# A change to a kernel

A Trainium2 kernel in raw Bass. Each change is traced through the code before it is run; then its result is given, and at the end why.

## The inputs

From the reference program:

~~~python
kernel_name = 'mk_cond_seq_d2_seqx_r4_13ce27'
~~~

The reference program's inputs, by name, type and shape:

~~~text
x: float32 [16, 256, 256]
cond_1024: float32 [16, 256]
mask_BxSxSx11_ik0: int32 [16, 256, 256, 11]
L0_cond_W_self: float32 [256, 512]
L0_cond_b_self: float32 [256]
L0_cond_w_bias: float32 [11]
L0_cond_b_bias: float32 []
L0_cond_Wq: float32 [2, 256, 256]
L0_cond_bq: float32 [2, 256]
L0_cond_Wk: float32 [2, 256, 256]
L0_cond_bk: float32 [2, 256]
L0_cond_Wout: float32 [2, 16, 16, 256]
L0_cond_bout: float32 [2, 256]
L1_cond_mat_qkv_w: float32 [768, 256]
L1_cond_q_bias: float32 [256]
L1_cond_v_bias: float32 [256]
L1_cond_scale_mul: float32 [1, 16, 1, 1]
L1_cond_proj_w: float32 [256, 256]
L1_cond_proj_b: float32 [256]
L1_cond_ada_w: float32 [1536, 256]
L1_cond_ada_b: float32 [1536]
L1_cond_fc1_w: float32 [1024, 256]
L1_cond_fc1_b: float32 [1024]
L1_cond_fc2_w: float32 [256, 1024]
L1_cond_fc2_b: float32 [256]
~~~

## The kernel

This version passes the check below. Parts that the changes do not touch are left out, as marked.

~~~python
from contextlib import ExitStack
import concourse.bass as bass
from concourse import mybir
from concourse.alu_op_type import AluOpType as ALU
F32 = mybir.dt.float32
BF16 = mybir.dt.bfloat16
I32 = mybir.dt.int32
ACT = mybir.ActivationFunctionType
AX_X = mybir.AxisListType.X
P = 128
B, N, F = 16, 256, 256
T = N // P
C2 = F // P
H, HD = 16, 16
HT = P // HD
M, L = 20, 11
G4 = 4 * M
# ... lines 18 to 23 left out
SLOT = 16
NSLOT = 6
KROWS = NSLOT * SLOT
Q_PARTS = (0, 0, 0, 1, 1, 2)
K_PARTS = (0, 1, 2, 0, 1, 0)
def ge(eng, sem, value):
    if not isinstance(value, int) or value > 0:
        eng.wait_ge(sem, value)
# ... lines 32 to 43 left out
def following(f):
    return None if f is None or (isinstance(f, int) and f == B - 1) else f + 1
def build(nc, t):
    with ExitStack() as top:
        def alloc(scope, name, shape, dt=F32):
            return scope.enter_context(nc.sbuf_tensor(name, shape, dt))
        def sems(scope, *names):
            return [scope.enter_context(nc.semaphore(n)) for n in names]
# ... lines 52 to 59 left out
        head_of_row = alloc(top, "head_of_row", [P, HT])
# ... lines 61 to 71 left out
        late_weights, = sems(top, "late_weights")
        LATE = 9 * 16
        with ExitStack() as graph:
# ... lines 75 to 83 left out
            k_all = alloc(graph, "k_all", [P, 2 * C2, B * M])
            v_all = alloc(graph, "v_all", [P, 2 * C2, B * M])
            with ExitStack() as setup:
# ... lines 87 to 96 left out
                x20 = alloc(setup, "x20", [P, C2, B * M])
                nz20 = alloc(setup, "nz20", [P, B * M])
                cond20 = alloc(setup, "cond20", [P, C2, B * M])
                feat20 = alloc(setup, "feat20", [P, C2, B * M])
                scale_in = alloc(setup, "scale_in", [P, H])
                (consts_set, first_in, ada_in, kv_in, small_in, exp_made, sig_made, silu_made, cond_mm,
                 cond_out, sum20_mm, nz_made, cond20_made, feat20_mm, feat20_made, kv_mm, kv_out,
                 ada_mm, ada_out, chain) = sems(
# ... lines 105 to 109 left out
                def _(sp):
# ... lines 111 to 113 left out
                    for k in range(C2):
                        sp.dma_start(x20[:, k, :].rearrange("p (b m) -> p b m", m=M),
                                     t["xT"][k * P:(k + 1) * P, :].rearrange("p (b n) -> p b n", b=B)[:, :, 0:M]
# ... lines 117 to 124 left out
                def _(pool):
# ... lines 126 to 134 left out
                    nc.gpsimd.affine_select(out=head_of_row[:], in_=head_of_row[:], compare_op=ALU.is_ge, fill=0.0,
                                            base=0, pattern=[[-HD, HT]], channel_multiplier=1).then_inc(chain, 1)
                    pool.wait_ge(chain, 3)
                    nc.gpsimd.affine_select(out=head_of_row[:], in_=head_of_row[:], compare_op=ALU.is_ge, fill=0.0,
                                            base=HD - 1, pattern=[[HD, HT]], channel_multiplier=-1).then_inc(consts_set, 1)
# ... lines 140 to 142 left out
                def _(act):
# ... lines 144 to 161 left out
                    for c in range(2 * C2):
                        act.wait_ge(kv_mm, 2 * c + 1)
                        nc.scalar.activation(k_all[:, c, :], ps[:, 4, 0:B * M], ACT.Identity,
                                             bias=b_k[:, c // C2, c % C2:c % C2 + 1]).then_inc(kv_out, 1)
                        act.wait_ge(kv_mm, 2 * c + 2)
                        nc.scalar.activation(v_all[:, c, :], ps[:, 5, 0:B * M], ACT.Copy).then_inc(kv_out, 1)
                @block.vector
                def _(dve):
# ... lines 170 to 173 left out
                    nc.vector.tensor_scalar(b_q[:], b_q[:], float(HD) ** -0.5, None, ALU.mult).then_inc(chain, 1)
# ... lines 175 to 180 left out
                    nc.vector.tensor_tensor(silu[:], condT[:], sig[:], ALU.mult).then_inc(silu_made, 1)
# ... lines 182 to 184 left out
                    nc.vector.tensor_scalar(nz20[:], ps[:, 1, 0:B * M], 0.0, None, ALU.not_equal).then_inc(nz_made, 1)
                    dve.wait_ge(nz_made, 1)
                    dve.wait_ge(cond_out, 1)
                    for k in range(C2):
                        nc.vector.tensor_tensor(cond20[:, k, :].rearrange("p (b m) -> p b m", m=M),
                                                nz20[:].rearrange("p (b m) -> p b m", m=M),
                                                q_cond[:, k, :].unsqueeze(2).broadcast_to([P, B, M]), ALU.mult).then_inc(cond20_made, 1)
                    dve.wait_ge(cond20_made, C2)
                    dve.wait_ge(feat20_mm, 1)
                    for k in range(C2):
                        nc.vector.scalar_tensor_tensor(out=feat20[:, k, :], in0=ps[:, 2 + k, 0:B * M], scalar=b_self[:, k:k + 1],
# ... lines 196 to 202 left out
                def _(pe):
# ... lines 204 to 210 left out
                    for k in range(C2):
                        mm = nc.tensor.matmul(ps[:, 1, 0:B * M], ones[:], x20[:, k, :], start=(k == 0), stop=(k == C2 - 1))
                    mm.then_inc(sum20_mm, 1)
                    for f in range(C2):
                        for k in range(C2):
                            mm = nc.tensor.matmul(ps[:, 2 + f, 0:B * M], w_x[:, k, f * P:(f + 1) * P], x20[:, k, :],
# ... lines 217 to 227 left out
                    for c in range(2 * C2):
                        d, f = c // C2, c % C2
                        for bank, w in ((4, w_k), (5, w_o)):
                            ge(pe, kv_out, 2 * c + bank - 5)
                            for k in range(C2):
                                mm = nc.tensor.matmul(ps[:, bank, 0:B * M], w[:, d, k, f * P:(f + 1) * P], feat20[:, k, :],
                                                      start=(k == 0), stop=(k == C2 - 1))
                            mm.then_inc(kv_mm, 1)
            graph_block(nc, graph, t, alloc, sems, ps, dict(
                x_res=x_res, ident=ident, ones=ones, head_of_row=head_of_row, w_x=w_x, w_q=w_q, b_self=b_self, b_q=b_q,
                b_out_sum=b_out_sum, w_label=w_label, b_label=b_label, q_cond=q_cond, k_all=k_all, v_all=v_all))
        with ExitStack() as attention:
            attention_block(nc, attention, t, alloc, sems, ps, dict(
                x_res=x_res, ident=ident, ident_b=ident_b, neg_half=neg_half, ln_eps=ln_eps, zero=zero, w_qkv=w_qkv, w_proj=w_proj, ada=ada,
                bias_qk=bias_qk, b_v=b_v, b_proj=b_proj, head_scale=head_scale, late_weights=late_weights, LATE=LATE))
        with ExitStack() as ffn:
            ffn_block(nc, ffn, t, alloc, sems, ps, dict(
# ... lines 245 to 247 left out
def graph_block(nc, scope, t, alloc, sems, ps, g):
    x_res, ident, ones, head_of_row = g["x_res"], g["ident"], g["ones"], g["head_of_row"]
    w_x, w_q, b_self, b_q, b_out_sum = g["w_x"], g["w_q"], g["b_self"], g["b_q"], g["b_out_sum"]
    w_label, b_label, q_cond, k_all, v_all = g["w_label"], g["b_label"], g["q_cond"], g["k_all"], g["v_all"]
    E2 = T * 2 * M
# ... lines 253 to 255 left out
    weighted = alloc(scope, "weighted", [P, E2 * L])
    count = alloc(scope, "count", [P, E2])
    no_edge = alloc(scope, "no_edge", [P, E2])
    label_bias = alloc(scope, "label_bias", [P, E2])
    edge_bias = alloc(scope, "edge_bias", [P, 2, T, 2, M])
    nz = alloc(scope, "nz", [P, N])
    cond = alloc(scope, "cond", [P, C2, N])
    qT = alloc(scope, "qT", [P, 2, 2, C2, N])
    k_blocks = alloc(scope, "k_blocks", [P, 2, 2 * C2, HT, M])
    v_masked = alloc(scope, "v_masked", [P, 2 * C2, HT, M])
    v_blocks = alloc(scope, "v_blocks", [G4, 2, H // 2, 64])
    scores = alloc(scope, "scores", [P, 2, 2, T, H, M])
    row_max = alloc(scope, "row_max", [P, 2, T, H])
    total = alloc(scope, "row_sum", [P, 2, T, H])
    inverse = alloc(scope, "row_inverse", [P, 2, T, H])
    weightT = alloc(scope, "weightT", [G4, 2, T, 4, P])
    outT = alloc(scope, "outT", [P, C2, N])
    xT_in, x_arrived, adj_in = (sems(scope, f"{n}_even", f"{n}_odd") for n in ("xT_in", "x_in_arrived", "adj_in"))
    (sums_mm, nz_made, cond_made, feat_mm, feat_out, q_mm, q_out, kb_made, vm_made, vt_mm,
     vb_made, cnt_made, lab_w, lab_made, neg_made, edge_made, aff_mm, aff_out, max_made, shifted, exp_made,
     sum_made, rec_made, norm_made, wT_mm, wT_out, pv_mm, outT_made, out_mm, x_made) = sems(
        scope, "sums_mm", "nz_made_g", "cond_made", "feat_mm", "feat_out", "q_mm", "q_out",
        "kb_made", "vm_made", "vt_mm", "vb_made", "cnt_made", "lab_w", "lab_made", "neg_made", "edge_made",
        "aff_mm", "aff_out", "max_made", "shifted", "exp_made_g", "sum_made", "rec_made", "norm_made", "wT_mm", "wT_out",
        "pv_mm", "outT_made", "out_mm", "x_made")
    block = scope.enter_context(nc.Block())
    def feat_at(b):
        return x_res[:, bass.ds(b * T, T), :]
    @block.sync
    def _(sp):
        def turn(f, b, c, par):
            if f is not None:
                ge(sp, feat_mm, f - 1)
                sp.dma_start(xT[:, par], t["xT"][:, bass.ds(f * N, N)].rearrange("(k p) n -> p k n", p=P)).then_inc(xT_in[par], 16)
                ge(sp, lab_w, f - 1)
                ge(sp, cnt_made, f - 1)
                sp.dma_start(adj[:, par].rearrange("p (t e) -> p t e", t=T),
                             t["adj"][bass.ds(f * N, N), :].rearrange("(t p) e -> p t e", p=P)).then_inc(adj_in[par], 16)
            if b is not None:
                ge(sp, x_made, b - 1)
                sp.dma_start(x_in[:, 1 - par], t["x"][bass.ds(b * N, N), :].rearrange("(t p) f -> p t f", p=P)
                             ).then_inc(x_arrived[1 - par], 16)
        turns(turn, sp, 3)
    @block.gpsimd
    def _(pool):
        own = head_of_row[:].unsqueeze(2).broadcast_to([P, HT, M])
        def shift(b, par, d):
            pool.wait_ge(max_made, 2 * b + d + 1)
            nc.gpsimd.tensor_tensor(scores[:, par, d], scores[:, par, d], row_max[:, d].unsqueeze(3).broadcast_to([P, T, H, M]),
                                    ALU.subtract).then_inc(shifted, 1)
        def normalise(b, par, d):
            pool.wait_ge(rec_made, 2 * b + d + 1)
            nc.gpsimd.tensor_tensor(scores[:, par, d], scores[:, par, d], inverse[:, d].unsqueeze(3).broadcast_to([P, T, H, M]),
# ... lines 309 to 318 stand in the diff
                for k in range(2 * C2):
                    nc.gpsimd.tensor_tensor(k_blocks[:, par, k], k_all[:, k, bass.ds(f * M, M)].unsqueeze(1).broadcast_to([P, HT, M]),
# ... lines 321 to 326 stand in the diff
    @block.scalar
    def _(act):
        def exponentials(b, par, d):
            act.wait_ge(shifted, 2 * b + d + 1)
            nc.scalar.activation(scores[:, par, d], scores[:, par, d], ACT.Exp).then_inc(exp_made, 1)
        def take_queries(f, par, d):
            act.wait_ge(q_mm, 2 * f + d + 1)
            for k in range(C2):
                nc.scalar.activation(qT[:, par, d, k, :], halves(ps, 2 + d)[:, k, :], ACT.Identity,
                                     bias=b_q[:, d, k:k + 1], scale=float(HD) ** -0.5).then_inc(q_out, 1)
        def take_weights(c, d):
            act.wait_ge(wT_mm, 2 * c + d + 1)
            ge(act, pv_mm, c)
            nc.scalar.activation(weightT[:, d], ps[0:G4, 6:8, :].rearrange("p t (c n) -> p t c n", c=4),
                                 ACT.Copy).then_inc(wT_out, 1)
        def turn(f, b, c, par):
            if f is not None:
                act.wait_ge(nz_made, f + 1)
                ge(act, feat_out, f)
                for k in range(C2):
                    nc.scalar.activation(cond[:, k, :], nz[:], ACT.Identity, bias=b_self[:, k:k + 1],
                                         scale=q_cond[:, k, bass.ds(f, 1)]).then_inc(cond_made, 1)
            if c is not None:
                take_weights(c, 0)
                take_weights(c, 1)
            if f is not None:
                take_queries(f, par, 0)
            if b is not None:
                exponentials(b, 1 - par, 0)
                act.wait_ge(vt_mm, 2 * b + 2)
                ge(act, pv_mm, b - 1)
                nc.scalar.activation(v_blocks[:, 1 - par], ps[0:G4, 0, :].rearrange("p (c v) -> p c v", v=64),
                                     ACT.Copy).then_inc(vb_made, 1)
                exponentials(b, 1 - par, 1)
            if f is not None:
                ge(act, aff_mm, 2 * (f - 1))
                take_queries(f, par, 1)
        turns(turn, act, 3)
    @block.vector
    def _(dve):
        def raw_scores(b, par, d):
            dve.wait_ge(edge_made, b + 1)
            dve.wait_ge(aff_mm, 2 * b + d + 1)
            ge(dve, wT_mm, 2 * (b - 2) + d + 1)
            for tt in range(T):
                nc.vector.tensor_tensor(
                    scores[:, par, d, tt], ps[:, 4 + tt, 0:H * M].rearrange("p (h m) -> p h m", m=M),
                    edge_bias[:, par, tt, d, :].unsqueeze(1).broadcast_to([P, H, M]), ALU.add).then_inc(aff_out, 1)
            dve.wait_ge(aff_out, T * (2 * b + d + 1))
            nc.vector.tensor_reduce(row_max[:, d], scores[:, par, d], AX_X, ALU.max).then_inc(max_made, 1)
        def nonzero(f):
            dve.wait_ge(sums_mm, f + 1)
            ge(dve, cond_made, C2 * f)
# ... lines 380 to 384 left out
        def label_products(f, par):
# ... lines 386 to 388 left out
            nc.vector.tensor_tensor(weighted[:].rearrange("p (e l) -> p e l", l=L), edges,
                                    w_label[:].unsqueeze(1).broadcast_to([P, E2, L]), ALU.mult).then_inc(lab_w, 1)
        def label_sums(f, par):
            dve.wait_ge(cnt_made, f + 1)
            nc.vector.tensor_scalar(no_edge[:], count[:], 0.0, NEG, ALU.is_le, ALU.mult).then_inc(neg_made, 1)
# ... lines 394 to 412 left out
        def residual(c, par):
# ... lines 414 to 416 left out
            nc.vector.scalar_tensor_tensor(
                out=x_res[:, bass.ds(c * T, T), :].rearrange("p t f -> p (t f)"), in0=ps[:, 0, :], scalar=0.0,
# ... lines 419 to 443 left out
    def _(pe):
        def raw_scores(b, par, d):
# ... lines 446 to 448 left out
            if d == 0:
                pe.wait_ge(nz_made, B if following(b) is None else b + 2)
                pe.wait_ge(vm_made, 2 * C2 * (b + 1))
                ge(pe, x_made, b - 1)
            else:
                pe.wait_ge(vt_mm, 2 * b + 1)
            for tt in range(T):
                for k in range(C2):
                    mm = nc.tensor.matmul(ps[:, 4 + tt, k * HT * M:(k + 1) * HT * M], qT[:, par, d, k, tt * P:(tt + 1) * P],
# ... lines 458 to 480 left out
        def values_transposed(b, j):
            for k in range(2 * C2):
                o = (2 * k + j) * 64
                mm = nc.tensor.transpose(ps[0:G4, 0, o:o + 64],
                                         v_masked[64 * j:64 * j + 64, k, 4 * j:4 * j + 4].rearrange("p h m -> p (h m)"),
                                         ident[64 * j:64 * j + 64, 64 * j:64 * j + 64])
            mm.then_inc(vt_mm, 1)
# ... lines 488 to 528 left out
                values_transposed(b, 1)
            if c is not None:
                output_channels(c, par, B if f is None else f + 1)
            if f is not None:
                queries(f, 1)
            if c is not None:
                output_tokens(c, B if b is None else b + 1)
        turns(turn, pe, 3)
def norm_stats(nc, x_res, b, stats, stats_made):
    for tt in range(T):
        nc.vector.bn_stats(stats[:, tt, :], x_res[:, bass.ds(b * T + tt, 1), :].rearrange("p a f -> p (a f)")).then_inc(stats_made, 1)
def norm_moments(nc, stats, mean_var, mv_made):
    for tt in range(T):
        nc.vector.bn_aggr(mean_var[:, tt, :], stats[:, tt, :]).then_inc(mv_made, 1)
def norm_root(pool, nc, b, mean_var, g, var_eps, rstd, mv_made, eps_made, rstd_made):
    pool.wait_ge(mv_made, T * (b + 1))
    nc.gpsimd.tensor_tensor(var_eps[:], mean_var[:, :, 1], g["ln_eps"][:], ALU.add).then_inc(eps_made, 1)
    pool.wait_ge(eps_made, b + 1)
    nc.gpsimd.tensor_tensor(rstd[:], var_eps[:], g["neg_half"][:], ALU.pow).then_inc(rstd_made, 1)
def attention_block(nc, scope, t, alloc, sems, ps, g):
    x_res, ident, ident_b = g["x_res"], g["ident"], g["ident_b"]
    w_qkv, w_proj, ada, bias_qk = g["w_qkv"], g["w_proj"], g["ada"], g["bias_qk"]
    b_v, b_proj, head_scale = g["b_v"], g["b_proj"], g["head_scale"]
    HH = T * 2 * H
    parts_dram = nc.dram_tensor("parts_dram", (2, HT, 3, HD, C2 * N), BF16, kind="Internal").ap()
    stats = alloc(scope, "stats", [P, T, 6])
    mean_var = alloc(scope, "mean_var", [P, T, 2])
    var_eps = alloc(scope, "var_eps", [P, T])
    rstd = alloc(scope, "rstd", [P, T])
    x_hat = alloc(scope, "x_hat", [P, T, F])
    x1T = alloc(scope, "x1T", [P, 2, C2, N])
    qk = alloc(scope, "qk", [P, T, 2 * F])
    squares = alloc(scope, "squares", [P, T, 2 * F])
    sum_sq = alloc(scope, "sum_sq", [P, HH])
    minus_half = alloc(scope, "minus_half", [P, HH])
    root = [alloc(scope, f"root{i}", [P, HH]) for i in range(2)]
    root_sq = alloc(scope, "root_sq", [P, HH])
    root_err = alloc(scope, "root_err", [P, HH])
    qkn = alloc(scope, "qkn", [P, T, 2 * F])
    parts = alloc(scope, "parts", [P, 2, 3, C2 * N], BF16)
    rest = alloc(scope, "rest", [P, 2, C2 * N])
    q_stack = alloc(scope, "q_stack", [KROWS + 1, 2, H, N], BF16)
    k_stack = alloc(scope, "k_stack", [KROWS + 1, 2, H, N], BF16)
    v_ones = alloc(scope, "v_ones", [P, 2, T, H, 2 * HD])
    neg_max = alloc(scope, "neg_max", [P, T, H], BF16)
    neg_maxT = alloc(scope, "neg_maxT", [HT, 2, N], BF16)
    probsT = alloc(scope, "probsT", [P, 4, 1024])
    o_sumsT = alloc(scope, "o_sumsT", [P, 2, 2 * N])
    denom = alloc(scope, "denom", [P, T, H])
    o_tok = alloc(scope, "o_tok", [P, T, F])
    oT = alloc(scope, "oT", [P, C2, N])
    projT = alloc(scope, "projT", [P, C2, N])
    b_gated = alloc(scope, "b_gated", [P, C2, B])
    (stats_made, mv_made, eps_made, rstd_made, xhat_made, xt_mm, x1_out, qk_mm, qk_out, v_mm, v_out, sq_made, ss_made,
     root_step, qkn_made, qkt_mm, high_made, rest_made, mid_made, low_made, parts_out, stack_in, s_mm, max_made, m_mm, m_out,
     m_low_in, m_high_in, st_mm, exp_made, pv_mm, os_out, otok_mm, den_made, otok_made, ot_mm, ot_out, proj_mm, proj_out,
     res_mm, res_made, consts, gated_bias) = sems(
        scope, "stats_made", "mv_made", "eps_made", "rstd_made", "xhat_made", "xt_mm", "x1_out", "qk_mm", "qk_out", "v_mm",
        "v_out", "sq_made", "ss_made", "root_step", "qkn_made", "qkt_mm", "high_made", "rest_made", "mid_made", "low_made",
        "parts_out", "stack_in", "s_mm", "max_made_a", "m_mm", "m_out", "m_low_in", "m_high_in", "st_mm", "exp_made_a",
        "pv_mm_a", "os_out", "otok_mm", "den_made", "otok_made", "ot_mm", "ot_out", "proj_mm", "proj_out", "res_mm",
        "res_made", "consts", "gated_bias")
    m_row_in = (m_low_in, m_high_in)
    block = scope.enter_context(nc.Block())
    SLOTS = 10
    ROW_GROUPS = 16
    FIRST = (0, 0, 0, 0, 0, 2, 3, 6, 8, 11, 14)
    def groups(b, s):
        return () if b is None else range(FIRST[s], FIRST[s + 1])
    def late_groups(c, s):
        return range(FIRST[SLOTS] + s, FIRST[SLOTS] + s + 1) if c is not None and FIRST[SLOTS] + s < ROW_GROUPS else ()
    def group_bank(n):
        return 3 + (n if n < 10 else n + 1) % 3
    def maxima_bank(i):
        return 3 + (10, 17)[i] % 3
    @block.sync
    def _(sp):
        def max_row(b, par, i):
            sp.wait_ge(m_out, 2 * b + i + 1)
            sp.dma_start(q_stack[KROWS:KROWS + 1, par, HT * i:HT * (i + 1)], neg_maxT[:, i, :]).then_inc(m_row_in[i], 16)
        def turn(f, b, c, d, par):
            if c is not None:
                max_row(c, par, 1)
            if f is not None:
                ge(sp, stack_in, f * (9 * 16))
                for part, made in enumerate((high_made, mid_made, low_made)):
                    for w in range(2):
                        sp.wait_ge(made, 2 * f + w + 1)
                        sp.dma_start(parts_dram[w, :, part], parts[:, w, part]).then_inc(parts_out, 16)
            if b is not None:
                max_row(b, 1 - par, 0)
            if f is not None:
                sp.wait_ge(parts_out, 6 * 16 * (f + 1))
                ge(sp, st_mm, f * 8 - 8)
                def rows(stack, at, n):
                    return stack[at * SLOT:(at + n) * SLOT, par].rearrange("p (h c) n -> p h (c n)", c=C2)
                def whole(w, part, n):
                    return parts_dram[w, :, part:part + n].rearrange("h a d x -> (a d) h x")
                for slot, part in enumerate(Q_PARTS):
                    sp.dma_start(rows(q_stack, slot, 1), whole(0, part, 1)).then_inc(stack_in, 16)
                for slot, n in ((0, 3), (3, 2), (5, 1)):
                    sp.dma_start(rows(k_stack, slot, n), whole(1, 0, n)).then_inc(stack_in, 16)
# ... lines 631 to 641 stand in the diff
                norm_root(pool, nc, ahead, mean_var, g, var_eps, rstd, mv_made, eps_made, rstd_made)
            if f is not None:
                for w in range(2):
                    pool.wait_ge(mid_made, 2 * f + w + 1)
                    nc.gpsimd.tensor_tensor(parts[:, w, 2, :], rest[:, w, :], parts[:, w, 1, :], ALU.subtract).then_inc(low_made, 1)
        turns(turn, pool, 4)
    @block.scalar
    def _(act):
        def shift_scale(n, par):
            act.wait_ge(xt_mm, n + 1)
            ge(act, v_mm, n - 1)
            for k in range(C2):
                nc.scalar.activation(x1T[:, par, k, :], halves(ps, 1)[:, k, :], ACT.Identity,
                                     bias=ada[:, 4 * C2 + k, bass.ds(n, 1)],
                                     scale=ada[:, 2 * C2 + k, bass.ds(n, 1)]).then_inc(x1_out, 1)
        def square(f, tt):
            act.wait_ge(qk_out, T * f + tt + 1)
            ge(act, ss_made, T * f)
            nc.scalar.activation(squares[:, tt, :], qk[:, tt, :], ACT.Square).then_inc(sq_made, 1)
        def take_v(b, par):
            act.wait_ge(v_mm, b + 1)
            ge(act, pv_mm, 4 * (b - 1))
            if isinstance(b, int):
                ge(act, consts, 2)
            nc.scalar.activation(v_ones[:, par, :, :, 0:HD], halves(ps, 0).rearrange("p t (h d) -> p t h d", d=HD),
                                 ACT.Copy).then_inc(v_out, 1)
        def take_maxima(b, par, i):
            act.wait_ge(m_mm, 2 * b + i + 1)
            ge(act, m_row_in[i], 16 * b)
            nc.scalar.activation(neg_maxT[:, i, :], ps[0:HT, maxima_bank(i), 0:N // 2].bitcast(BF16), ACT.Copy).then_inc(m_out, 1)
        def probabilities(c, s):
            act.wait_ge(st_mm, 8 * c + s + 1)
            ge(act, pv_mm, 4 * c + s // 2 - 1)
            nc.scalar.activation(probsT[:, s % 4, :], ps[:, 6:8, :].rearrange("p a n -> p (a n)"),
                                 ACT.Exp).then_inc(exp_made, 1)
        def take_sums(c, i):
            act.wait_ge(pv_mm, 4 * c + 2 * i + 2)
            ge(act, otok_mm, c)
            nc.scalar.activation(o_sumsT[:, i, :], ps[:, 2, :], ACT.Copy).then_inc(os_out, 1)
        def add_bias_v(d):
            act.wait_ge(ot_mm, d + 1)
            ge(act, proj_mm, d)
            for k in range(C2):
                nc.scalar.activation(oT[:, k, :], halves(ps, 0)[:, k, :], ACT.Identity, bias=b_v[:, k:k + 1]).then_inc(ot_out, 1)
        def gate(d):
            act.wait_ge(proj_mm, d + 1)
            ge(act, res_mm, d)
            if isinstance(d, int):
                ge(act, gated_bias, C2)
            for k in range(C2):
                nc.scalar.activation(projT[:, k, :], halves(ps, 1)[:, k, :], ACT.Identity, bias=b_gated[:, k, bass.ds(d, 1)],
                                     scale=ada[:, k, bass.ds(d, 1)]).then_inc(proj_out, 1)
        def turn(f, b, c, d, par):
            for s in range(SLOTS):
                if c is not None and s < 8:
                    probabilities(c, s)
                if f is not None and s < 2:
                    square(f, s)
                if c is not None and s == 2:
                    take_maxima(c, par, 1)
                if b is not None and s == 2:
                    take_v(b, 1 - par)
                if d is not None and s == 4:
                    add_bias_v(d)
                if f is not None and s == 5:
                    ge(act, parts_out, 6 * 16 * f)
                    for w in range(2):
                        act.wait_ge(qkt_mm, 2 * f + w + 1)
                        nc.scalar.activation(parts[:, w, 0, :], ps[:, 1 - w, :], ACT.Copy).then_inc(high_made, 1)
                if c is not None and s == 6:
                    take_sums(c, 0)
                if f is not None and s == 6:
                    for w in range(2):
                        act.wait_ge(rest_made, 2 * f + w + 1)
                        nc.scalar.activation(parts[:, w, 1, :], rest[:, w, :], ACT.Copy).then_inc(mid_made, 1)
                if d is not None and s == 7:
                    gate(d)
                if b is not None and s == 8:
                    take_maxima(b, 1 - par, 0)
            if following(f) is not None:
# ... lines 722 to 727 left out
    def _(dve):
        def normalise(n):
            dve.wait_ge(rstd_made, n + 1)
            ge(dve, xt_mm, n)
            for tt in range(T):
                nc.vector.tensor_scalar(x_hat[:, tt, :], x_res[:, bass.ds(n * T + tt, 1), :].rearrange("p a f -> p (a f)"),
                                        mean_var[:, tt, 0:1], rstd[:, tt:tt + 1], ALU.subtract, ALU.mult).then_inc(xhat_made, 1)
# ... lines 735 to 741 left out
            dve.wait_ge(root_step, f * STEPS + n)
        def sum_squares(f, tt):
            dve.wait_ge(sq_made, T * f + tt + 1)
            nc.vector.tensor_reduce(sum_sq[:, tt * 2 * H:(tt + 1) * 2 * H], squares[:, tt].rearrange("p (h d) -> p h d", d=HD), AX_X,
                                    ALU.add).then_inc(ss_made, 1)
        def first_guess(f):
            dve.wait_ge(ss_made, T * (f + 1))
            link(f, 1, nc.vector.tensor_scalar(sum_sq[:], sum_sq[:], NORM_EPS2, None, ALU.max))
            nc.vector.tensor_scalar(minus_half[:], sum_sq[:], -0.5, None, ALU.mult).then_inc(root_step, 1)
            link(f, 3, nc.vector.tensor_scalar(root[0][:].bitcast(I32), sum_sq[:].bitcast(I32), 1, None, ALU.arith_shift_right))
            link(f, 4, nc.vector.tensor_scalar(root[1][:].bitcast(I32), root[0][:].bitcast(I32), -1.0, SEED, ALU.mult, ALU.add))
        def newton(f, n):
            old, new = root[(n + 1) % 2], root[n % 2]
            link(f, 3 * n + 5, nc.vector.tensor_tensor(root_sq[:], old[:], old[:], ALU.mult))
            link(f, 3 * n + 6, nc.vector.tensor_tensor(root_err[:], root_sq[:], minus_half[:], ALU.mult))
            link(f, 3 * n + 7, nc.vector.scalar_tensor_tensor(out=new[:], in0=root_err[:], scalar=1.5, in1=old[:],
                                                              op0=ALU.add, op1=ALU.mult))
        def unit_qk(f):
            norm = root[0]
            by = norm[:].rearrange("p (t w h) -> p t w h", t=T, w=2)
            link(f, STEPS, nc.vector.tensor_tensor(by[:, :, 0, :], by[:, :, 0, :], head_scale[:].unsqueeze(1).broadcast_to([P, T, H]),
                                                   ALU.mult))
            ge(dve, qkt_mm, 2 * f)
            nc.vector.tensor_tensor(qkn[:].rearrange("p t (h d) -> p (t h) d", d=HD), qk[:].rearrange("p t (h d) -> p (t h) d", d=HD),
                                    norm[:].unsqueeze(2).broadcast_to([P, HH, HD]), ALU.mult).then_inc(qkn_made, 1)
        def maxima(b, n):
            if n == 0:
                ge(dve, m_mm, 2 * b)
            dve.wait_ge(s_mm, ROW_GROUPS * b + n + 1)
            pair, tt = n // 2, n % 2
            nc.vector.tensor_reduce(neg_max[:, tt, 2 * pair:2 * pair + 2], halves(ps, group_bank(n)), AX_X, ALU.max,
                                    negate=True).then_inc(max_made, 1)
        def rests(f):
            for w in range(2):
                dve.wait_ge(high_made, 2 * f + w + 1)
                ge(dve, low_made, 2 * f)
                nc.vector.tensor_tensor(rest[:, w, :], ps[:, 1 - w, :], parts[:, w, 0, :], ALU.subtract).then_inc(rest_made, 1)
        def divide(d):
            dve.wait_ge(otok_mm, d + 1)
            places = ps[:, 0:2, :].rearrange("p t (g d) -> p t g d", d=2 * HD)
            nc.vector.reciprocal(denom[:], places[:, :, :, HD]).then_inc(den_made, 1)
            dve.wait_ge(den_made, d + 1)
            ge(dve, ot_mm, d)
            for tt in range(T):
                nc.vector.tensor_tensor(o_tok[:, tt, :].rearrange("p (c h d) -> p h c d", c=C2, d=HD),
                                        places[:, tt, :, 0:HD].rearrange("p (h c) d -> p h c d", c=C2),
                                        denom[:, tt, :].rearrange("p (h c) -> p h c", c=C2).unsqueeze(3).broadcast_to([P, HT, C2, HD]),
                                        ALU.mult).then_inc(otok_made, 1)
        def residual(d):
            dve.wait_ge(res_mm, d + 1)
            x = x_res[:, bass.ds(d * T, T), :].rearrange("p t f -> p (t f)")
            nc.vector.tensor_tensor(x, ps[:, 0, :], x, ALU.add).then_inc(res_made, 1)
        norm_stats(nc, x_res, 0, stats, stats_made)
# ... lines 795 to 800 stand in the diff
        def turn(f, b, c, d, par):
            ahead = following(f)
            for s in range(SLOTS):
                for n in late_groups(c, s):
                    maxima(c, n)
                if f is not None and s < 2:
                    take_qk(f, s)
                if f is not None and s == 1:
                    sum_squares(f, 0)
                if ahead is not None and s == 5:
                    norm_stats(nc, x_res, ahead, stats, stats_made)
                    dve.wait_ge(stats_made, T * (f + 2))
                if f is not None and s == 3:
                    newton(f, 0)
                    newton(f, 1)
                for n in groups(b, s):
                    maxima(b, n)
                if f is not None and s == 2:
                    sum_squares(f, 1)
                    first_guess(f)
                if d is not None and s == 3:
                    divide(d)
                if f is not None and s == 3:
                    newton(f, 2)
                    unit_qk(f)
                if f is not None and s == 5:
                    rests(f)
                if ahead is not None and s == 5:
                    norm_moments(nc, stats, mean_var, mv_made)
                if ahead is not None and s == 7:
                    normalise(ahead)
                if d is not None and s == 8:
                    residual(d)
        turns(turn, dve, 4)
    @block.tensor
    def _(pe):
        pe.wait_ge(g["late_weights"], g["LATE"])
        def norm_transposed(n, d):
            pe.wait_ge(xhat_made, T * (n + 1))
            if d is not None:
                pe.wait_ge(proj_out, C2 * (d + 1))
            else:
                ge(pe, rest_made, 2 * n - 1)
            for tt in range(T):
                for k in range(C2):
                    mm = nc.tensor.transpose(halves(ps, 1)[:, k, tt * P:(tt + 1) * P], x_hat[:, tt, k * P:(k + 1) * P], ident[:])
            mm.then_inc(xt_mm, 1)
        def make_qk(f, par, tt):
            pe.wait_ge(x1_out, C2 * (f + 1))
            if tt == 0:
                ge(pe, res_made, f - 3)
                if isinstance(f, int):
                    ge(pe, rest_made, 2 * f)
            for k in range(C2):
                mm = nc.tensor.matmul(ps[:, tt, :], x1T[:, par, k, tt * P:(tt + 1) * P], w_qkv[:, k, 0:2 * F],
                                      start=(k == 0), stop=(k == C2 - 1))
            mm.then_inc(qk_mm, 1)
        def make_v(b, par, f):
            if f is not None:
                pe.wait_ge(qk_out, T * f + 1)
            else:
                ge(pe, res_made, b - 2)
            for tt in range(T):
                for k in range(C2):
                    mm = nc.tensor.matmul(halves(ps, 0)[:, tt, :], x1T[:, par, k, tt * P:(tt + 1) * P], w_qkv[:, k, 2 * F:3 * F],
                                          start=(k == 0), stop=(k == C2 - 1))
            mm.then_inc(v_mm, 1)
        def row_scores(b, par, n):
            if n == 0:
                pe.wait_ge(stack_in, 9 * 16 * (b + 1))
            if n == 12:
                pe.wait_ge(m_out, 2 * b + 1)
            elif n == 2:
                ge(pe, m_out, 2 * b)
            else:
                ge(pe, max_made, ROW_GROUPS * b + n - (1 if n < 2 or 10 <= n <= 11 else 2))
            pair, tt = n // 2, n % 2
            for j in range(2):
                mm = nc.tensor.matmul(halves(ps, group_bank(n))[:, j, :],
                                      q_stack[0:KROWS, par, 2 * pair + j, tt * P:(tt + 1) * P], k_stack[0:KROWS, par, 2 * pair + j, :],
                                      start=True, stop=True)
            mm.then_inc(s_mm, 1)
        def max_transposed(b, i):
            pe.wait_ge(max_made, ROW_GROUPS * b + 8 * (i + 1))
            for tt in range(T):
                mm = nc.tensor.transpose(ps[0:HT, maxima_bank(i), tt * P // 2:(tt + 1) * P // 2].bitcast(BF16),
                                         neg_max[:, tt, HT * i:HT * (i + 1)], ident_b[:])
            mm.then_inc(m_mm, 1)
        def split_qk(f, d):
            pe.wait_ge(qkn_made, f + 1)
            for w in range(2):
                if w == 1:
                    ge(pe, v_out, f)
                    if d is not None:
                        pe.wait_ge(ot_out, C2 * (d + 1))
                for tt in range(T):
                    for k in range(C2):
                        mm = nc.tensor.transpose(halves(ps, 1 - w)[:, k, tt * P:(tt + 1) * P],
                                                 qkn[:, tt, w * F + k * P:w * F + (k + 1) * P], ident[:])
                mm.then_inc(qkt_mm, 1)
        def col_scores(c, par, s):
            if s % 4 == 0:
                pe.wait_ge(m_row_in[s // 4], 16 * (c + 1))
            ge(pe, exp_made, 8 * c + s)
            for j in range(2):
                place = 2 * s + j
                for kt in range(T):
                    mm = nc.tensor.matmul(ps[:, 6 + j, kt * N:(kt + 1) * N], k_stack[:, par, place, kt * P:(kt + 1) * P],
                                          q_stack[:, par, place, :], start=True, stop=True)
            mm.then_inc(st_mm, 1)
        def values(c, par, hg):
            if hg % 2 == 0:
                ge(pe, os_out, 2 * c + hg // 2)
            pe.wait_ge(exp_made, 8 * c + 2 * hg + 2)
            for kt in range(T):
                for j in range(4):
                    place = 4 * hg + j
                    mm = nc.tensor.matmul(halves(ps, 2)[32 * j:32 * j + 32, hg % 2, :],
                                          v_ones[:, par, kt, HT * (place % 2) + place // 2, :],
                                          probsT[:, (2 * hg + j // 2) % 4, (j % 2) * 2 * N + kt * N:(j % 2) * 2 * N + (kt + 1) * N],
                                          start=(kt == 0), stop=(kt == T - 1))
            mm.then_inc(pv_mm, 1)
        def output_tokens(d, f):
            pe.wait_ge(os_out, 2 * (d + 1))
            pe.wait_ge(v_out, min(d + 3, B) if isinstance(d, int) else d + 3)
            if f is not None:
                pe.wait_ge(qk_out, T * (f + 1))
            else:
                pe.wait_ge(rest_made, 2 * B)
                ge(pe, res_made, d)
                ge(pe, proj_out, C2 * d)
            for tt in range(T):
                for hg in range(4):
                    o = (hg % 2) * N + tt * P
                    mm = nc.tensor.transpose(ps[:, tt, hg * P:(hg + 1) * P], o_sumsT[:, hg // 2, o:o + P], ident[:])
            mm.then_inc(otok_mm, 1)
        def output_channels(d):
            pe.wait_ge(otok_made, T * (d + 1))
            for tt in range(T):
                for k in range(C2):
                    mm = nc.tensor.transpose(halves(ps, 0)[:, k, tt * P:(tt + 1) * P], o_tok[:, tt, k * P:(k + 1) * P], ident[:])
            mm.then_inc(ot_mm, 1)
        def project(d, f):
            pe.wait_ge(ot_out, C2 * (d + 1))
            if f is not None:
                pe.wait_ge(rest_made, 2 * f + 1)
            for m in range(C2):
                for k in range(C2):
                    mm = nc.tensor.matmul(halves(ps, 1)[:, m, :], w_proj[:, k, m * P:(m + 1) * P], oT[:, k, :],
                                          start=(k == 0), stop=(k == C2 - 1))
            mm.then_inc(proj_mm, 1)
        def residual(d, f):
            pe.wait_ge(proj_out, C2 * (d + 1))
            if f is not None:
                pe.wait_ge(rest_made, 2 * (f + 1))
            for tt in range(T):
                for k in range(C2):
                    mm = nc.tensor.transpose(ps[:, 0, (C2 * tt + k) * P:(C2 * tt + k + 1) * P], projT[:, k, tt * P:(tt + 1) * P],
                                             ident[:])
            mm.then_inc(res_mm, 1)
# ... lines 961 to 992 left out
def ffn_block(nc, scope, t, alloc, sems, ps, g):
# ... lines 994 to 997 left out
    mean_var = alloc(scope, "mean_var_f", [P, T, 2])
    var_eps = alloc(scope, "var_eps_f", [P, T])
    rstd = alloc(scope, "rstd_f", [P, T])
# ... lines 1001 to 1005 left out
    (stats_made, mv_made, eps_made, rstd_made, xhat_made, xt_mm, x2_out, fc1_mm, gelu_made, fc2_mm, outT_made, out_mm,
     result_made) = sems(
        scope, "stats_made_f", "mv_made_f", "eps_made_f", "rstd_made_f", "xhat_made_f", "xt_mm_f", "x2_out", "fc1_mm",
        "gelu_made", "fc2_mm", "outT_made_f", "out_mm_f", "result_made")
    stored = sems(scope, "stored_even", "stored_odd")
    block = scope.enter_context(nc.Block())
    @block.sync
    def _(sp):
        def turn(f, b, c, par):
            if c is not None:
                sp.wait_ge(result_made, c + 1)
                sp.dma_start(t["out"][bass.ds(c * N, N), :].rearrange("(t p) f -> p t f", p=P),
# ... lines 1018 to 1022 left out
    def _(pool):
        norm_root(pool, nc, 0, mean_var, g, var_eps, rstd, mv_made, eps_made, rstd_made)
        def turn(f, b, c, par):
            if following(f) is not None:
                norm_root(pool, nc, following(f), mean_var, g, var_eps, rstd, mv_made, eps_made, rstd_made)
        turns(turn, pool, 3)
    @block.scalar
    def _(act):
        def shift_scale(n):
            act.wait_ge(xt_mm, n + 1)
            ge(act, fc1_mm, DT // 2 * n)
            for k in range(C2):
                nc.scalar.activation(x2T[:, k, :], halves(ps, 0)[:, k, :], ACT.Identity, bias=ada[:, 5 * C2 + k, bass.ds(n, 1)],
                                     scale=ada[:, 3 * C2 + k, bass.ds(n, 1)]).then_inc(x2_out, 1)
# ... lines 1037 to 1050 left out
    def _(dve):
        def normalise(n):
            dve.wait_ge(rstd_made, n + 1)
            ge(dve, xt_mm, n)
            for tt in range(T):
                nc.vector.tensor_scalar(x_hat[:, tt, :], x_res[:, bass.ds(n * T + tt, 1), :].rearrange("p a f -> p (a f)"),
                                        mean_var[:, tt, 0:1], rstd[:, tt:tt + 1], ALU.subtract, ALU.mult).then_inc(xhat_made, 1)
        def turn(f, b, c, par):
# ... lines 1059 to 1062 left out
            if c is not None:
                dve.wait_ge(fc2_mm, c + 1)
                ge(dve, out_mm, c)
                for k in range(C2):
                    nc.vector.tensor_scalar(outT[:, k, :], halves(ps, 5)[:, k, :], b_fc2[:, k:k + 1],
                                            ada[:, C2 + k, bass.ds(c, 1)], ALU.add, ALU.mult).then_inc(outT_made, 1)
            if ahead is not None:
                norm_moments(nc, stats, mean_var, mv_made)
            if c is not None:
                dve.wait_ge(out_mm, c + 1)
                ge(dve, stored[par], loads(c, par) - 16)
                nc.vector.tensor_tensor(result[:, par, :], ps[:, 6, :],
                                        x_res[:, bass.ds(c * T, T), :].rearrange("p t f -> p (t f)"), ALU.add).then_inc(result_made, 1)
# ... lines 1076 to 1079 left out
        norm_moments(nc, stats, mean_var, mv_made)
# ... lines 1081 to 1129 left out
def kernel(x, cond_1024, mask_BxSxSx11_ik0, L0_cond_W_self, L0_cond_b_self, L0_cond_w_bias, L0_cond_b_bias, L0_cond_Wq,
# ... lines 1131 to 1141 left out
    adj = np.stack([mask[:, :, :M, :], np.swapaxes(mask[:, :M, :, :], 1, 2)], axis=2)
    arrays = {
        "x": flat, "xT": flat.T, "adj": adj.reshape(B * N, 2 * M * L), "condT": np.asarray(cond_1024).T,
# ... lines 1145 to 1164 left out
~~~

## The check

Each version is built for the chip and then run in the instruction-level simulator with its race detector on. The run must end, and the outputs must be finite and agree with the reference within bounds. A version can fail by a data race, a semaphore race, a deadlock, NaN or inf, wrong values, a read of memory that it has not written, or a refusal by the build. The simulator fills memory that was never written with NaN and refuses most reads of bytes that still belong to an earlier tile.

## Change 1, to the kernel above

~~~diff
--- before.py
+++ after.py
@@ -309,10 +309,6 @@
                                     ALU.mult).then_inc(norm_made, 1)
         def turn(f, b, c, par):
             if b is not None:
-                ge(pool, vt_mm, 2 * b)
-                for k in range(2 * C2):
-                    nc.gpsimd.tensor_tensor(v_masked[:, k], v_all[:, k, bass.ds(b * M, M)].unsqueeze(1).broadcast_to([P, HT, M]),
-                                            own, ALU.mult).then_inc(vm_made, 1)
                 shift(b, 1 - par, 0)
             if f is not None:
                 ge(pool, aff_mm, 2 * (f - 1))
@@ -321,6 +317,12 @@
                                             own, ALU.mult).then_inc(kb_made, 1)
             if b is not None:
                 shift(b, 1 - par, 1)
+            if f is not None:
+                ge(pool, vt_mm, 2 * f)
+                for k in range(2 * C2):
+                    nc.gpsimd.tensor_tensor(v_masked[:, k], v_all[:, k, bass.ds(f * M, M)].unsqueeze(1).broadcast_to([P, HT, M]),
+                                            own, ALU.mult).then_inc(vm_made, 1)
+            if b is not None:
                 normalise(b, 1 - par, 0)
                 normalise(b, 1 - par, 1)
         turns(turn, pool, 3)
@@ -631,11 +633,10 @@
         turns(turn, sp, 4)
     @block.gpsimd
     def _(pool):
-        nc.gpsimd.memset(v_ones[:], 1.0).then_inc(consts, 1)
+        norm_root(pool, nc, 0, mean_var, g, var_eps, rstd, mv_made, eps_made, rstd_made)
+        pool.wait_ge(rstd_made, 1)
+        nc.gpsimd.memset(k_stack[KROWS:KROWS + 1], 1.0).then_inc(consts, 1)
         pool.wait_ge(consts, 1)
-        nc.gpsimd.memset(k_stack[KROWS:KROWS + 1], 1.0).then_inc(consts, 1)
-        pool.wait_ge(consts, 2)
-        norm_root(pool, nc, 0, mean_var, g, var_eps, rstd, mv_made, eps_made, rstd_made)
         def turn(f, b, c, d, par):
             ahead = following(f)
             if ahead is not None:
@@ -795,6 +796,7 @@
         dve.wait_ge(stats_made, T)
         norm_moments(nc, stats, mean_var, mv_made)
         normalise(0)
+        nc.vector.memset(v_ones[:], 1.0).then_inc(consts, 1)
         dve.wait_ge(g["late_weights"], g["LATE"])
         for k in range(C2):
             nc.vector.tensor_scalar(b_gated[:, k, :], ada[:, k, :], b_proj[:, k:k + 1], None, ALU.mult).then_inc(gated_bias, 1)
~~~

### Trace

1. Hunks in order.
 - Graph Pool `turn`, removal: the `v_masked` build for `b` (wait on `vt_mm` 2b, four products from `v_all` at `b * M`, each incrementing `vm_made`) leaves the start of the turn.
 - Graph Pool `turn`, addition: the same build for `f` goes after `shift(b, 1 - par, 1)` and before both `normalise` calls, waiting on `vt_mm` 2f.
 - Attention Pool prologue: `norm_root` for 0 moves first, a wait on `rstd_made` 1 is added, the `v_ones` memset goes, the `k_stack` row memset increments `consts`, and the wait is on `consts` 1.
 - Attention DVE prologue: `nc.vector.memset(v_ones[:], 1.0).then_inc(consts, 1)` after `normalise(0)`.

2. Does `v_masked`, a single buffer, get overwritten while PE reads it? `values_transposed(b, j)` ends in `mm.then_inc(vt_mm, 1)`, two per graph. At f=0 the wait is skipped. At f=1, b=0, Pool waits for `vt_mm` 2, both transposes of graph 0. At f=7 it waits for 14; at f=15, for 30. The Trainium skill's TensorE page says matmuls complete in program order, so the last one's increment covers the group. `ge(pool, vt_mm, 2 * f)` closes the overwrite.

3. Does PE still get the right values? `pe.wait_ge(vm_made, 2 * C2 * (b + 1))` asks for 4 at b=0, 32 at b=7, 64 at b=15. Pool makes increments 1–4 with f=0, 29–32 with f=7, 61–64 with f=15. The count for b=1 cannot be reached early, because increments 5–8 all belong to graph 1. The slice `bass.ds(f * M, M)` is in range (15·20+20 = 320 = B·M). The values agree.

4. Can the new wait close a cycle? At f=1 Pool has issued `shift(0, ..., 0)`, the `k_blocks` of 1 and `shift(0, ..., 1)` before waiting for `vt_mm` 2. PE's printed prerequisites from other engines are `vm_made` 4, made in the previous turn, and `nz_made` 2 from DVE. ACT needs only the shifts before its own `vt_mm` wait. `normalise(0, ...)`, now behind the wait, feeds the weight transposes of the later `c` stage. PE's lines 488–528 are left out, so the full order there cannot be checked; nothing printed closes a cycle.

5. Did `vm_made` also carry an order on `normalise`? Before, `vm_made` for b came after `normalise` of b-1 on Pool; now it comes before. `inverse` of b-1 is read by that `normalise`. A new `inverse` needs the exponentials of b, which wait on `shifted` 2b+d+1, and that shift follows `normalise` of b-1 on Pool; each core takes its instructions in turn and completion needs all eight. `scores` reuse has `ge(dve, wT_mm, 2 * (b - 2) + d + 1)`. The reciprocal's own lines are left out. No printed line breaks this.

6. Is the DVE memset legal and ordered? `v_ones` is fp32 in SBUF, [128, 2048 elements], and DVE may write it. ACT's first writes into it come after `ge(act, consts, 2)` for an integer `b`. Total increments on `consts` are one from Pool and one from DVE, so 2 means both are complete. That reader is sound.

7. What does `pool.wait_ge(consts, 1)` mean now? Before, both increments came from Pool with a wait between them: 1 was the `v_ones` memset, 2 the `k_stack` memset. Now Pool goes: `rstd_made` reaches 1, memset of `k_stack`, wait for `consts` 1. DVE goes: `rstd_made` reaches 1 inside `normalise(0)`, two `tensor_scalar` instructions, memset of `v_ones`, increment `consts`. Both start from the same `rstd_made` event, and no later semaphore orders one memset against the other. So value 1 can come from Pool or from DVE. Is there a line that holds DVE back until Pool has passed? The printed DVE prologue has none: after `normalise(0)` comes the memset, and `late_weights` is waited on only afterwards.

8. Does the ambiguity harm data? The row of `k_stack` is later covered by ACT's wait for 2 and `v_out`, so stale bytes are not the evident result. The wait itself remains one that two unordered increments can meet, on every schedule as an ordering fact.

9. `rstd_made` 1 in Pool is met only by Pool's own first `norm_root`. `eps_made` and `mv_made` keep their single producers, and the next `rstd` write waits on `mv_made` 4, which DVE issues after `normalise(0)`. Those are clean.

10. Weighing: the graph hunks hold as far as printed. The fault is on `consts`, shared by Pool and DVE while Pool waits for the partial value 1. The forecast is a semaphore race in the attention prologue, ahead of any wrong value.

Verdict before the run: it fails with a semaphore race (chance of passing: 15 in 100).

### Result

The version failed with a semaphore race.

~~~text
SemaphoreRace: Pool (I-2348) waits for semaphore $198 consts >= 1, which can be met by DVE (I-3161) (incremented it to 1) and also by Pool (I-2346) (incremented it to 2): on hardware the wait may pass after either.
~~~

## Trying a fix

Step 7 found this fault. The message's Pool wait I-2348 is `pool.wait_ge(consts, 1)`; DVE I-3161 is the `v_ones` memset and Pool I-2346 the `k_stack` row memset. Either unordered increment can meet 1. The wait has to count both, as ACT's wait for 2 does.

~~~diff
--- before.py
+++ after.py
@@ -637,5 +637,5 @@
         pool.wait_ge(rstd_made, 1)
         nc.gpsimd.memset(k_stack[KROWS:KROWS + 1], 1.0).then_inc(consts, 1)
-        pool.wait_ge(consts, 1)
+        pool.wait_ge(consts, 2)
         def turn(f, b, c, d, par):
             ahead = following(f)
~~~

Only two increments of `consts` exist, one per memset, so a wait for 2 passes only when both are complete and neither can stand in for the other. The new risk is a cycle, but the DVE memset needs only `normalise(0)`, whose `rstd_made` 1 Pool has already supplied before this wait. The moved `v_masked` build could still hide a fault in the left-out PE order of the graph block, though the detector reached the attention block first. Chance of passing: 88 in 100.

The patched version passed the check.

The run confirms that the wait for 2 clears the race and closes no cycle in the simulator; the patched version was not run on a chip. It cures the fault: Pool's wait now counts both memsets. The order it adds on the DVE memset is one that Pool meets soon after in any case, since `mv_made` 4, which Pool's next `norm_root` awaits, comes later on DVE. The try's "has to count both" is too strict: a separate semaphore for each memset would also remove the ambiguity. The forecast's "the detector reached the attention block first" is wrong as a reading: in `build`, `graph_block` comes before `attention_block`.

## Why change 1 failed

The deciding rule: for a wait for at least a count, an increment that it did not count is safe when ordered after the wait, or after the increments that were counted; one ordered after neither races if it can stand in for a counted one. The message shows it applied. In the passing kernel Pool made both increments with the wait for 1 between them, so the second always came after that wait.

On a chip the early pass likely harms nothing (not run): Pool's later printed code never touches `k_stack`. ACT's `ge(act, consts, 2)` needs both memsets, and PE's `m_row_in` wait follows ACT's `take_maxima`, which comes after `take_v` and that wait, provided the first `b` is an integer; `turns` is left out.

The trace in hindsight. Step 7 decided it: it set Pool's wait for 1 beside the two producers and found no order between the memsets. One clause of step 4 was too wide: "ACT needs only the shifts" holds for Pool's work alone, and there only for the first shift, since the second is awaited after `vt_mm`; before its `vt_mm` wait ACT also waits on `nz_made`, `feat_out` and `q_mm`. Recounted: `vm_made` 4, 32 and 64; `vt_mm` 2, 14 and 30; `mv_made` 4; and 2048 elements per partition in `v_ones` all hold.

Steps 4 and 5 rested partly on left-out PE and DVE lines. The graph hunks are unchanged in the patched version, so its simulator pass settles the doubts about deadlock and stale `inverse` for the check only. Step 8 gave ACT's wait and `v_out` as cover for the `k_stack` row; the printed wait inside `col_scores` itself is `m_row_in`.

To carry over. When one of several increments of a semaphore moves to another engine, check every wait for less than the full total, the old engine's own included, and ask which unordered increment could meet it.
